# Probability transpose moved from the PE to VectorE 32×32 blocks and SBUF-to-SBUF DMA, with new query, mask and value layouts

A Trainium2 kernel in Tile, reviewed for correctness before it was run.

## The reference

~~~python
import numpy as np
import jax
import jax.numpy as jnp
def _softmax(x, axis=-1):
    return jax.nn.softmax(x, axis=axis)
def _gelu(x):
    return jax.nn.gelu(x, approximate=True)
def _silu(x):
    return jax.nn.silu(x)
def _sigmoid(x):
    return jax.nn.sigmoid(x)
def _layernorm(x, axis=-1, eps=1e-05):
    m = jnp.mean(x, axis=axis, keepdims=True)
    v = jnp.var(x, axis=axis, keepdims=True)
    return (x - m) / jnp.sqrt(v + eps)
def _scatter_add(tgt, idx, src, axis=0):
    return tgt.at[idx].add(src)
def _segment_sum(src, seg, n):
    return jax.ops.segment_sum(src, seg, n)
kernel_name = 'mk_seq_preln_d1_jaxref_r4_b99a35'
def setup_inputs(seed: int=0):
    np.random.seed(seed)
    _w = jnp.asarray
    def _L0_attn_setup():
        import jax, jax.numpy as jnp
        import numpy as np
        DIM, H, KV, HD, WIN = (256, 16, 4, 64, 128)
        EPS = 1e-06
        def rmsnorm(x, w, eps=EPS):
            return x * jax.lax.rsqrt(jnp.mean(x * x, axis=-1, keepdims=True) + eps) * w
        key = jax.random.key(seed)
        ks = jax.random.split(key, 7)
        B, T = (4, 512)
        s = 0.02
        return {'x': jax.random.normal(ks[0], (B, T, DIM), dtype=jnp.float32), 'wq': jax.random.normal(ks[1], (H * HD, DIM), dtype=jnp.float32) * s, 'wk': jax.random.normal(ks[2], (KV * HD, DIM), dtype=jnp.float32) * s, 'wv': jax.random.normal(ks[3], (KV * HD, DIM), dtype=jnp.float32) * s, 'wo': jax.random.normal(ks[4], (DIM, H * HD), dtype=jnp.float32) * s, 'q_norm_w': jnp.ones((HD,), dtype=jnp.float32), 'k_norm_w': jnp.ones((HD,), dtype=jnp.float32)}
    _L0_attn_in = _L0_attn_setup()
    def _L0_ffn_setup():
        import jax, jax.numpy as jnp
        import numpy as np
        key = jax.random.key(seed)
        ks = jax.random.split(key, 5)
        B, S, D_in, D_out, E, R = (4, 256, 256, 256, 8, 16)
        x = jax.random.normal(ks[0], (B, S, D_in), dtype=jnp.float32)
        weight = jax.random.normal(ks[1], (D_out, D_in), dtype=jnp.float32) / np.sqrt(D_in)
        gate_w = jax.random.normal(ks[2], (E, D_in), dtype=jnp.float32) / np.sqrt(D_in)
        lora_U = jax.random.normal(ks[3], (E, R, D_in), dtype=jnp.float32) / np.sqrt(D_in)
        lora_V = jax.random.normal(ks[4], (E, D_out, R), dtype=jnp.float32) / np.sqrt(R)
        return {'x': x, 'weight': weight, 'gate_w': gate_w, 'lora_U': lora_U, 'lora_V': lora_V}
    _L0_ffn_in = _L0_ffn_setup()
    _d = {'L0_attn_x': _L0_attn_in['x'], 'L0_attn_wq': _L0_attn_in['wq'], 'L0_attn_wk': _L0_attn_in['wk'], 'L0_attn_wv': _L0_attn_in['wv'], 'L0_attn_wo': _L0_attn_in['wo'], 'L0_attn_q_norm_w': _L0_attn_in['q_norm_w'], 'L0_attn_k_norm_w': _L0_attn_in['k_norm_w'], 'L0_ffn_weight': _L0_ffn_in['weight'], 'L0_ffn_gate_w': _L0_ffn_in['gate_w'], 'L0_ffn_lora_U': _L0_ffn_in['lora_U'], 'L0_ffn_lora_V': _L0_ffn_in['lora_V']}
    _x0 = _d['L0_attn_x']
    _d['L0_attn_x'] = jax.random.normal(jax.random.fold_in(jax.random.key(seed), 1), (32, 512, 256), dtype=_x0.dtype)
    del _x0
    return _d
def reference(L0_attn_x, L0_attn_wq, L0_attn_wk, L0_attn_wv, L0_attn_wo, L0_attn_q_norm_w, L0_attn_k_norm_w, L0_ffn_weight, L0_ffn_gate_w, L0_ffn_lora_U, L0_ffn_lora_V):
    def _L0_attn_ref(x, wq, wk, wv, wo, q_norm_w, k_norm_w):
        import jax, jax.numpy as jnp
        import numpy as np
        DIM, H, KV, HD, WIN = (256, 16, 4, 64, 128)
        EPS = 1e-06
        def rmsnorm(x, w, eps=EPS):
            return x * jax.lax.rsqrt(jnp.mean(x * x, axis=-1, keepdims=True) + eps) * w
        B, T, D = x.shape
        rep = H // KV
        q = (x @ wq.T).reshape(B, T, H, HD)
        k = (x @ wk.T).reshape(B, T, KV, HD)
        v = (x @ wv.T).reshape(B, T, KV, HD)
        q = rmsnorm(q, q_norm_w)
        k = rmsnorm(k, k_norm_w)
        k = jnp.repeat(k, rep, axis=2)
        v = jnp.repeat(v, rep, axis=2)
        scores = jnp.einsum('bqhd,bkhd->bhqk', q, k) / jnp.sqrt(jnp.float32(HD))
        i = jnp.arange(T)[:, None]
        j = jnp.arange(T)[None, :]
        mask = (i >= j) & (i - j < WIN)
        scores = jnp.where(mask, scores, -jnp.inf)
        attn = jax.nn.softmax(scores, axis=-1)
        y = jnp.einsum('bhqk,bkhd->bqhd', attn, v).reshape(B, T, H * HD)
        return y @ wo.T
    def _L0_ffn_ref(x, weight, gate_w, lora_U, lora_V):
        import jax, jax.numpy as jnp
        import numpy as np
        scaling = 1.0 / lora_U.shape[1]
        B, S, D_in = x.shape
        xt = x.reshape(-1, D_in)
        gate = jax.nn.softmax(xt @ gate_w.T, axis=-1)
        base = xt @ weight.T
        t = jnp.einsum('nh,erh->ner', xt, lora_U)
        lora = jnp.einsum('ne,eor,ner->no', gate, lora_V, t)
        out = base + scaling * lora
        return out.reshape(B, S, -1)
    x = L0_attn_x
    x = x + _L0_attn_ref(_layernorm(x, axis=-1), L0_attn_wq, L0_attn_wk, L0_attn_wv, L0_attn_wo, L0_attn_q_norm_w, L0_attn_k_norm_w)
    x = x + _L0_ffn_ref(_layernorm(x, axis=-1), L0_ffn_weight, L0_ffn_gate_w, L0_ffn_lora_U, L0_ffn_lora_V)
    return x
_drawn_inputs = setup_inputs
def setup_inputs(seed=0):
    import zlib
    import numpy as np
    out = dict(_drawn_inputs(seed))
    spreads = {'L0_attn_q_norm_w': (1.0, 0.6), 'L0_attn_k_norm_w': (1.0, 0.6)}
    factors = {'L0_ffn_gate_w': 3.823}
    for name, (base, spread) in spreads.items():
        noise = np.random.default_rng([zlib.crc32(name.encode()), seed]).standard_normal(out[name].shape)
        drawn = base * np.exp(spread * noise) if base else spread * noise
        out[name] = jnp.asarray(drawn.astype(out[name].dtype))
    for name, factor in factors.items():
        out[name] = (out[name] * factor).astype(out[name].dtype)
    return out
~~~

## The kernel before

This version passed the check below.

~~~python
from contextlib import ExitStack
import concourse.bass as bass
import concourse.tile as tile
from concourse import mybir
from concourse._compat import with_exitstack
from concourse.masks import make_identity
F32 = mybir.dt.float32
I32 = mybir.dt.int32
AF = mybir.ActivationFunctionType
ALU = mybir.AluOpType
AX = mybir.AxisListType
P = 128
D = 256
HD = 64
KV = 4
REP = 4
ND = D // P
NCH = KV * REP // 2
E = 8
R = 16
ER = E * R
LN_EPS = 1e-5
RMS_EPS = 1e-6
MASKED = -1e30
@with_exitstack
def tile_window_attn_lora_ffn(
    ctx: ExitStack,
    tc: tile.TileContext,
    x: bass.AP,
    wq: bass.AP,
    wkv: bass.AP,
    wo: bass.AP,
    norm_w: bass.AP,
    w_ug: bass.AP,
    w_base: bass.AP,
    w_v: bass.AP,
    out: bass.AP,
):
    nc = tc.nc
    B, T, _ = x.shape
    NT = T // P
    N = B * NT
    GP = KV // 2
    NH = KV * REP
    QD = NH * HD
    KD = KV * HD
    UG = ER + E
    H = P // 2
    const = ctx.enter_context(tc.tile_pool(name="const", bufs=1))
    seq = ctx.enter_context(tc.tile_pool(name="seq", bufs=3))
    att = ctx.enter_context(tc.tile_pool(name="att", bufs=3))
    ffn = ctx.enter_context(tc.tile_pool(name="ffn", bufs=3))
    small = ctx.enter_context(tc.tile_pool(name="small", bufs=4))
    ps_pair = ctx.enter_context(tc.tile_pool(name="ps_pair", bufs=3, space=bass.MemoryType.PSUM))
    ps_one = ctx.enter_context(tc.tile_pool(name="ps_one", bufs=2, space=bass.MemoryType.PSUM))
    def pair(name):
        return ps_pair.tile([P, 2, 512], F32, tag="pair", name=name)
    def bank(name):
        return ps_one.tile([P, 512], F32, tag="bank", name=name)
    class Seq:
        pass
    seqs = {}
    def load_x(b):
        if b < B:
            s = seqs[b] = Seq()
            s.x = seq.tile([P, NT, D], F32, tag="x", name=f"x_{b}", bufs=4)
            nc.sync.dma_start(s.x, x[b].rearrange("(t p) d -> p t d", p=P))
    load_x(0)
    wkv_sb = const.tile([P, ND, 2 * KD], F32, name="wkv_sb")
    nc.scalar.dma_start(wkv_sb, wkv.rearrange("(c p) f -> p c f", p=P))
    wq_sb = const.tile([P, ND, QD], F32, name="wq_sb")
    nc.scalar.dma_start(wq_sb, wq.rearrange("(c p) f -> p c f", p=P))
    nw_sb = const.tile([P, 2], F32, name="nw_sb")
    nc.scalar.dma_start(nw_sb, norm_w)
    load_x(1)
    wo_sb = const.tile([P, NCH, D], F32, name="wo_sb")
    nc.scalar.dma_start(wo_sb, wo.rearrange("(c p) f -> p c f", p=P))
    wf_sb = const.tile([P, ND, UG + D], F32, name="wf_sb")
    nc.scalar.dma_start(wf_sb[:, :, :UG], w_ug.rearrange("(c p) f -> p c f", p=P))
    nc.scalar.dma_start(wf_sb[:, :, UG:], w_base.rearrange("(c p) f -> p c f", p=P))
    wv_raw = const.tile([P, D], F32, name="wv_raw")
    nc.scalar.dma_start(wv_raw, w_v)
    ident = const.tile([P, P], F32, name="ident")
    make_identity(nc, ident)
    ones = const.tile([P, REP, P], F32, name="ones")
    nc.gpsimd.memset(ones, 1.0)
    over = const.tile([P, 2, 2, H], F32, name="over")
    for e, cmp in enumerate((ALU.is_ge, ALU.is_gt)):
        sign = 1 - 2 * e
        for hh in range(2):
            rows = slice(hh * H, (hh + 1) * H)
            nc.gpsimd.affine_select(
                out=over[rows, e], in_=ones[rows, 0:2, :H], compare_op=cmp, fill=0.0, base=0,
                pattern=[[0, 2], [-sign, H]], channel_multiplier=sign,
            )
    below = const.tile([P, 2, REP, P], F32, name="below")
    upto = const.tile([P, 2, REP, P], F32, name="upto")
    for half in range(2):
        nc.gpsimd.affine_select(
            out=below[:, half], in_=ones, compare_op=ALU.is_gt, fill=0.0, base=0,
            pattern=[[0, REP], [-1, P]], channel_multiplier=1,
        )
        nc.gpsimd.affine_select(
            out=upto[:, half], in_=ones, compare_op=ALU.is_ge, fill=0.0, base=0,
            pattern=[[0, REP], [1, P]], channel_multiplier=-1,
        )
    masked = const.tile([P, 2, H], F32, name="masked")
    nc.gpsimd.memset(masked, MASKED)
    minus_half = const.tile([P, NH + KV], F32, name="minus_half")
    nc.vector.memset(minus_half, -0.5)
    key_w = const.tile([P, 1], F32, name="key_w")
    nc.vector.tensor_scalar(key_w, nw_sb[:, 0:1], nw_sb[:, 1:2], HD**-0.5, ALU.mult, ALU.mult)
    wv_sb = const.tile([P, D], F32, name="wv_sb")
    nc.vector.tensor_scalar(wv_sb, wv_raw, 1.0 / R, None, ALU.mult)
    def rsqrt(o, v, n):
        nc.gpsimd.tensor_tensor(o, v, minus_half[:, :n], ALU.pow)
    class LayerNorm:
        def __init__(self, src, name):
            self.src, self.name = src, name
        def stats(self):
            st = small.tile([P, nc.vector.BN_STATS_DIM], F32, tag="ln_st", name=f"ln_st_{self.name}")
            nc.vector.bn_stats(st, self.src)
            self.mv = small.tile([P, nc.vector.BN_AGGR_DIM], F32, tag="ln_mv", name=f"ln_mv_{self.name}")
            nc.vector.bn_aggr(self.mv, st)
            ve = small.tile([P, 1], F32, tag="ln_ve", name=f"ln_ve_{self.name}")
            nc.vector.tensor_scalar(ve, self.mv[:, 1:2], LN_EPS, None, ALU.add)
            self.rs = small.tile([P, 1], F32, tag="ln_rs", name=f"ln_rs_{self.name}")
            rsqrt(self.rs, ve, 1)
        def apply(self, dst):
            nc.vector.tensor_scalar(dst, self.src, self.mv[:, 0:1], self.rs, ALU.subtract, ALU.mult)
    class Tile:
        def __init__(self, i):
            self.i = i
            self.b, self.t = divmod(i, NT)
            self.n = f"{self.b}_{self.t}"
            self.s = seqs[self.b]
            self.tok = slice(self.t * P, (self.t + 1) * P)
            self.S, self.sc, self.nmax, self.ex, self.den = {}, {}, {}, {}, {}
            self.own, self.before = {}, {}
        def ln1_stats(self):
            self.ln1 = LayerNorm(self.s.x[:, self.t, :], f"a{self.n}")
            self.ln1.stats()
        def ln1_apply(self):
            self.xn = ffn.tile([P, D], F32, tag="xn", name=f"xn_{self.n}", bufs=2)
            self.ln1.apply(self.xn)
        def xnT_pe(self):
            self.p_xnT = bank(f"xnT_ps_{self.n}")
            for c in range(ND):
                nc.tensor.transpose(
                    self.p_xnT[:, c * P : (c + 1) * P], self.xn[:, c * P : (c + 1) * P], ident
                )
        def xnT_copy(self):
            self.xnT = ffn.tile([P, ND, P], F32, tag="xnT", name=f"xnT_{self.n}", bufs=3)
            nc.scalar.copy(self.xnT.rearrange("p c t -> p (c t)"), self.p_xnT[:, : ND * P])
        def kv_pe(self):
            self.p_kv = bank(f"kv_ps_{self.n}")
            for c in range(ND):
                nc.tensor.matmul(
                    self.p_kv, self.xnT[:, c, :], wkv_sb[:, c, :], start=(c == 0), stop=(c == ND - 1)
                )
        def kv_copy(self):
            if self.t == 0:
                self.s.kv = seq.tile([P, NT, 2 * KD], F32, tag="kv", name=f"kv_{self.b}")
            nc.scalar.copy(self.s.kv[:, self.t, :], self.p_kv)
        def kv_squares(self):
            self.ksq = att.tile([P, KD], F32, tag="ksq", name=f"ksq_{self.n}", bufs=2)
            k = self.s.kv[:, self.t, :KD]
            nc.gpsimd.tensor_tensor(self.ksq, k, k, ALU.mult)
        def q_pe(self):
            self.p_q = pair(f"q_ps_{self.n}")
            for gp in range(GP):
                for c in range(ND):
                    nc.tensor.matmul(
                        self.p_q[:, gp, :], self.xnT[:, c, :], wq_sb[:, c, gp * 512 : (gp + 1) * 512],
                        start=(c == 0), stop=(c == ND - 1),
                    )
        def q_copy(self):
            self.q = att.tile([P, QD], F32, tag="q", name=f"q_{self.n}", bufs=2)
            nc.scalar.copy(self.q, self.p_q.rearrange("p g f -> p (g f)"))
        def q_squares(self):
            self.qsq = att.tile([P, QD], F32, tag="qsq", name=f"qsq_{self.n}", bufs=2)
            nc.gpsimd.tensor_tensor(self.qsq, self.q, self.q, ALU.mult)
        def qk_sums(self):
            ms = small.tile([P, NH + KV], F32, tag="ms", name=f"ms_{self.n}")
            nc.vector.tensor_reduce(
                ms[:, NH:], self.ksq.rearrange("p (g d) -> p g d", d=HD), AX.X, ALU.add
            )
            nc.vector.tensor_reduce(
                ms[:, :NH], self.qsq.rearrange("p (g d) -> p g d", d=HD), AX.X, ALU.add
            )
            self.ms = ms
            nc.vector.tensor_scalar(ms, ms, 1.0 / HD, RMS_EPS, ALU.mult, ALU.add)
        def qk_scale(self):
            rs = small.tile([P, NH + KV], F32, tag="rs", name=f"rs_{self.n}")
            rsqrt(rs, self.ms, NH + KV)
            self.rs = rs
        def qk_apply(self):
            self.kn = att.tile([P, KD], F32, tag="kn", name=f"kn_{self.n}", bufs=2)
            nc.gpsimd.tensor_tensor(
                self.kn.rearrange("p (g d) -> p g d", d=HD),
                self.s.kv[:, self.t, :KD].rearrange("p (g d) -> p g d", d=HD),
                self.rs[:, NH:].unsqueeze(2).to_broadcast([P, KV, HD]),
                ALU.mult,
            )
            self.qn = att.tile([P, QD], F32, tag="qn", name=f"qn_{self.n}", bufs=2)
            nc.gpsimd.tensor_tensor(
                self.qn.rearrange("p (g d) -> p g d", d=HD),
                self.q.rearrange("p (g d) -> p g d", d=HD),
                self.rs[:, :NH].unsqueeze(2).to_broadcast([P, NH, HD]),
                ALU.mult,
            )
        def qkT_pe(self):
            self.p_qT = pair(f"qT_ps_{self.n}")
            for c in range(NCH):
                gp, hh = divmod(c, REP)
                qT = self.p_qT[:, gp].rearrange("p (e h q) -> p h e q", e=2, h=REP)
                nc.tensor.transpose(
                    qT[:, hh], self.qn[:, c * P : (c + 1) * P], ident
                )
            self.p_kT = bank(f"kT_ps_{self.n}")
            for gp in range(GP):
                nc.tensor.transpose(
                    self.p_kT[:, gp * P : (gp + 1) * P], self.kn[:, gp * P : (gp + 1) * P], ident
                )
        def qT_copy(self):
            self.qT = att.tile([P, GP, 2, REP * H], F32, tag="qT", name=f"qT_{self.n}", bufs=2)
            nc.scalar.copy(
                self.qT.rearrange("p g e f -> p (g e f)"), self.p_qT.rearrange("p g f -> p (g f)")
            )
        def kT_copy(self):
            if self.t == 0:
                self.s.kT = seq.tile([P, GP, T], F32, tag="kT", name=f"kT_{self.b}", bufs=2)
            nc.vector.tensor_scalar(
                self.s.kT[:, :, self.tok],
                self.p_kT[:, : GP * P].rearrange("p (g t) -> p g t", g=GP),
                key_w, None, ALU.mult,
            )
        def scores_pe(self, gp):
            pss = [
                pair(f"s_ps_{self.n}_{gp}_{half}").rearrange("p a (h k) -> p (a h) k", k=2 * P)
                for half in range(2)
            ]
            for e in range(2):
                k0 = (self.t - 1) * P + e * H
                k1 = k0 + 3 * H
                o1 = 2 * P - e * H
                o0 = o1 - 3 * H
                if k0 < 0:
                    o0, k0 = o0 - k0, 0
                for hp in range(2):
                    for half in range(2):
                        rows = slice(half * HD, (half + 1) * HD)
                        nc.tensor.matmul(
                            pss[half][:, 2 * e + hp, o0:o1],
                            self.qT[rows, gp, e, hp * P : (hp + 1) * P],
                            self.s.kT[rows, gp, k0:k1],
                            start=True, stop=True,
                        )
            self.S[gp] = pss
        def scores_copy(self, gp):
            self.sc_flat = att.tile([P, 8 * P + P], F32, tag="sc", name=f"sc_{self.n}_{gp}", bufs=2)
            sc = self.sc_flat[:, : 8 * P].rearrange("p (a h k) -> p a h k", a=2, k=P)
            if self.t == 0:
                nc.gpsimd.memset(sc[:, :, 0:2, :], MASKED)
            e0 = 2 if self.t == 0 else 0
            for half in range(2):
                nc.scalar.copy(sc[:, half, e0:], self.S[gp][half][:, e0:, H : H + P])
            self.sc[gp] = sc
        def scores_merge(self, gp):
            sc = self.sc[gp]
            for half in range(2):
                S = self.S[gp][half].rearrange("p h k -> p (h k)")
                src = S[:, 3 * H : 13 * H].rearrange("p (e v s) -> p e v s", e=2, s=H)[:, :, 0::4, :]
                o = half * 8 * H
                dst = self.sc_flat[:, o : o + 10 * H]
                dst = dst.rearrange("p (e v s) -> p e v s", e=2, s=H)[:, :, 0:3:2, :]
                if self.t > 0:
                    nc.vector.copy_predicated(dst, over.bitcast(I32), src)
                else:
                    nc.vector.copy_predicated(dst[:, 0], over[:, 0].bitcast(I32), src[:, 0])
                    nc.vector.copy_predicated(dst[:, 1], over[:, 1].bitcast(I32), masked)
            nmax = small.tile([P, 2, REP], F32, tag="nmax", name=f"nmax_{self.n}_{gp}")
            nc.vector.tensor_reduce(nmax, sc, AX.X, ALU.max, negate=True)
            self.nmax[gp] = nmax
        def exps(self, gp, half):
            if half == 0:
                self.ex[gp] = att.tile([P, 2, REP, P], F32, tag="ex", name=f"ex_{self.n}_{gp}", bufs=3)
                self.den[gp] = small.tile([P, 2, REP], F32, tag="den", name=f"den_{self.n}_{gp}")
            for hh in range(REP):
                nc.scalar.activation(
                    self.ex[gp][:, half, hh, :], self.sc[gp][:, half, hh, :], AF.Exp,
                    bias=self.nmax[gp][:, half, hh : hh + 1],
                    accum_out=self.den[gp][:, half, hh : hh + 1],
                )
        def probs(self, gp):
            rden = small.tile([P, 2, REP], F32, tag="rden", name=f"rden_{self.n}_{gp}")
            nc.vector.reciprocal(rden, self.den[gp])
            ex = self.ex[gp].rearrange("p a h k -> p (a h) k")
            nc.gpsimd.tensor_tensor(
                ex, ex,
                rden.rearrange("p a h -> p (a h)").unsqueeze(2).to_broadcast([P, 2 * REP, P]),
                ALU.mult,
            )
        def probsT_pe(self, gp):
            self.p_pT = pair(f"pT_ps_{self.n}_{gp}")
            pT = self.p_pT.rearrange("p a (x h e q) -> p a e x h q", x=2, h=2, e=2)
            for half in range(2):
                for u in range(REP):
                    e, hp = divmod(u, 2)
                    nc.tensor.transpose(pT[:, half, e, hp], self.ex[gp][:, half, u, :], ident)
        def probsT_split(self, gp):
            ptv = self.p_pT.rearrange("p a f -> p (a f)")
            if self.t > 0:
                before = att.tile([P, 2, REP * P], F32, tag="before", name=f"before_{self.n}_{gp}", bufs=4)
                nc.vector.tensor_tensor(
                    before.rearrange("p a f -> p (a f)"), ptv,
                    below.rearrange("p a h q -> p (a h q)"), ALU.mult,
                )
                self.before[gp] = before
            own = att.tile([P, 2, REP * P], F32, tag="own", name=f"own_{self.n}_{gp}", bufs=4)
            if self.t > 0:
                nc.vector.tensor_tensor(
                    own.rearrange("p a f -> p (a f)"), ptv,
                    upto.rearrange("p a h q -> p (a h q)"), ALU.mult,
                )
            else:
                nc.vector.tensor_copy(own.rearrange("p a f -> p (a f)"), ptv)
            self.own[gp] = own
        def values_pe(self):
            self.p_y = pair(f"y_ps_{self.n}")
            for gp in range(GP):
                parts = [(self.t, self.own[gp])]
                if self.t > 0:
                    parts.insert(0, (self.t - 1, self.before[gp]))
                for n, (t, w) in enumerate(parts):
                    for half in range(2):
                        v0 = (KV + 2 * gp + half) * HD
                        nc.tensor.matmul(
                            self.p_y[half * HD : (half + 1) * HD, gp, :],
                            self.s.kv[:, t, v0 : v0 + HD],
                            w[:, half, :],
                            start=(n == 0), stop=(n == len(parts) - 1),
                        )
        def values_copy(self):
            self.yT = ffn.tile([P, GP, REP * P], F32, tag="yT", name=f"yT_{self.n}", bufs=2)
            nc.scalar.copy(
                self.yT.rearrange("p g f -> p (g f)"), self.p_y.rearrange("p g f -> p (g f)")
            )
        def out_pe(self):
            self.p_o = bank(f"o_ps_{self.n}")
            for c in range(NCH):
                gp, hh = divmod(c, REP)
                nc.tensor.matmul(
                    self.p_o[:, :D], self.yT[:, gp, hh * P : (hh + 1) * P], wo_sb[:, c, :],
                    start=(c == 0), stop=(c == NCH - 1),
                )
        def out_add(self):
            self.h = ffn.tile([P, D], F32, tag="h", name=f"h_{self.n}")
            nc.vector.tensor_tensor(self.h, self.p_o[:, :D], self.s.x[:, self.t, :], ALU.add)
            self.ln2 = LayerNorm(self.h, f"f{self.n}")
            self.ln2.stats()
        def ln2_apply(self):
            self.hn = ffn.tile([P, D], F32, tag="hn", name=f"hn_{self.n}", bufs=2)
            self.ln2.apply(self.hn)
        def hT_pe(self):
            self.p_hT = bank(f"hT_ps_{self.n}")
            for c in range(ND):
                nc.tensor.transpose(
                    self.p_hT[:, c * P : (c + 1) * P], self.hn[:, c * P : (c + 1) * P], ident
                )
        def hT_copy(self):
            self.hT = ffn.tile([P, ND, P], F32, tag="hT", name=f"hT_{self.n}", bufs=2)
            nc.scalar.copy(self.hT.rearrange("p c t -> p (c t)"), self.p_hT[:, : ND * P])
        def ffn_pe(self):
            self.p_f = bank(f"f_ps_{self.n}")
            for c in range(ND):
                nc.tensor.matmul(
                    self.p_f[:, : UG + D], self.hT[:, c, :], wf_sb[:, c, :],
                    start=(c == 0), stop=(c == ND - 1),
                )
        def gate_max(self):
            self.gmax = small.tile([P, 1], F32, tag="gmax", name=f"gmax_{self.n}")
            nc.vector.tensor_reduce(self.gmax, self.p_f[:, ER:UG], AX.X, ALU.max, negate=True)
        def gate_exp(self):
            self.g = small.tile([P, E], F32, tag="g", name=f"g_{self.n}")
            self.gden = small.tile([P, 1], F32, tag="gden", name=f"gden_{self.n}")
            nc.scalar.activation(
                self.g, self.p_f[:, ER:UG], AF.Exp, bias=self.gmax, accum_out=self.gden
            )
        def gate_mul(self):
            rden = small.tile([P, 1], F32, tag="grden", name=f"grden_{self.n}")
            nc.vector.reciprocal(rden, self.gden)
            self.u = ffn.tile([P, E, R], F32, tag="u", name=f"u_{self.n}", bufs=2)
            nc.vector.scalar_tensor_tensor(
                self.u,
                self.p_f[:, :ER].rearrange("p (e r) -> p e r", r=R),
                rden,
                self.g.unsqueeze(2).to_broadcast([P, E, R]),
                ALU.mult,
                ALU.mult,
            )
        def uT_pe(self):
            self.p_uT = bank(f"uT_ps_{self.n}")
            nc.tensor.transpose(self.p_uT[:, :P], self.u.rearrange("p e r -> p (e r)"), ident)
        def uT_copy(self):
            self.uT = ffn.tile([P, P], F32, tag="uT", name=f"uT_{self.n}", bufs=2)
            nc.scalar.copy(self.uT, self.p_uT[:, :P])
        def lora_pe(self):
            nc.tensor.matmul(
                self.p_f[:, UG : UG + D], self.uT, wv_sb, start=False, stop=True,
                skip_group_check=True,
            )
        def store(self):
            res = ffn.tile([P, D], F32, tag="res", name=f"res_{self.n}")
            nc.vector.tensor_tensor(res, self.p_f[:, UG : UG + D], self.h, ALU.add)
            nc.sync.dma_start(out[self.b, self.tok, :], res)
    tiles = {}
    class Nothing:
        def __getattr__(self, name):
            return lambda *args: None
    nothing = Nothing()
    def at(i):
        return tiles[i] if 0 <= i < N else nothing
    def slot(i):
        j = i + 4
        if 0 <= j < N:
            if j % NT == 0:
                load_x(j // NT + 2)
            tiles[j] = Tile(j)
        at(i).scores_pe(0)
        at(i - 3).lora_pe()
        at(i - 1).probs(1)
        at(i).scores_copy(0)
        at(i).scores_merge(0)
        at(i - 3).store()
        at(i + 3).xnT_pe()
        at(i + 3).xnT_copy()
        at(i - 2).out_pe()
        at(i).exps(0, 0)
        at(i - 2).out_add()
        at(i + 1).qk_sums()
        at(i + 1).qk_scale()
        at(i - 1).probsT_pe(1)
        at(i - 1).probsT_split(1)
        at(i - 2).ln2_apply()
        at(i + 1).qk_apply()
        at(i).exps(0, 1)
        at(i + 2).kv_pe()
        at(i + 2).kv_copy()
        at(i - 1).values_pe()
        at(i).probs(0)
        at(i + 4).ln1_stats()
        at(i + 2).kv_squares()
        at(i - 2).hT_pe()
        at(i - 2).hT_copy()
        at(i - 1).values_copy()
        at(i).scores_pe(1)
        at(i + 4).ln1_apply()
        at(i).scores_copy(1)
        at(i + 1).qkT_pe()
        at(i + 1).qT_copy()
        at(i).scores_merge(1)
        at(i + 1).kT_copy()
        at(i - 2).ffn_pe()
        at(i - 2).gate_max()
        at(i - 2).gate_exp()
        at(i - 2).gate_mul()
        at(i).exps(1, 0)
        at(i + 2).q_pe()
        at(i + 2).q_copy()
        at(i + 2).q_squares()
        at(i - 2).uT_pe()
        at(i - 2).uT_copy()
        at(i).probsT_pe(0)
        at(i).probsT_split(0)
        at(i).exps(1, 1)
    with tc.manual_schedule(engines={mybir.EngineType.PE}):
        for i in range(-4, N + 3):
            slot(i)
_INS = ["x", "wq", "wkv", "wo", "norm_w", "w_ug", "w_base", "w_v"]
_OUTS = [((32, 512, 256), "float32")]
def kernel(**inputs):
    import numpy as np
    import concourse.bacc as bacc
    from concourse.bass_utils import run_bass_kernel_spmd
    a = {k: np.asarray(v) for k, v in inputs.items()}
    pairs = KV // 2
    wq = a["L0_attn_wq"].reshape(pairs, 2, REP, HD, D).transpose(4, 0, 2, 1, 3).reshape(D, -1)
    wo = a["L0_attn_wo"].reshape(D, pairs, 2, REP, HD).transpose(1, 3, 2, 4, 0).reshape(-1, D)
    laid = {
        "x": a["L0_attn_x"],
        "wq": wq,
        "wkv": np.concatenate([a["L0_attn_wk"].T, a["L0_attn_wv"].T], axis=1),
        "wo": wo,
        "norm_w": np.stack(
            [np.tile(a["L0_attn_q_norm_w"], 2), np.tile(a["L0_attn_k_norm_w"], 2)], axis=1
        ),
        "w_ug": np.concatenate(
            [a["L0_ffn_lora_U"].reshape(ER, D).T, a["L0_ffn_gate_w"].T], axis=1
        ),
        "w_base": a["L0_ffn_weight"].T,
        "w_v": a["L0_ffn_lora_V"].transpose(0, 2, 1).reshape(ER, D),
    }
    nc = bacc.Bacc("TRN2", target_bir_lowering=False, num_devices=1)
    arrays, args = {}, []
    for name in _INS:
        v = np.ascontiguousarray(laid[name])
        arrays[f"in_{name}_dram"] = v
        args.append(
            nc.dram_tensor(
                f"in_{name}_dram", v.shape, mybir.dt.from_np(v.dtype), kind="ExternalInput"
            ).ap()
        )
    for i, (shape, dtype) in enumerate(_OUTS):
        dt = mybir.dt.from_np(np.dtype(dtype))
        args.append(nc.dram_tensor(f"out_{i}_dram", shape, dt, kind="ExternalOutput").ap())
    with tile.TileContext(nc) as tc:
        tile_window_attn_lora_ffn(tc, *args)
    r = run_bass_kernel_spmd(nc, [arrays], core_ids=[0])
    return np.asarray(r.results[0]["out_0_dram"])
~~~

## The change

The change takes the probability transposes off the PE and out of PSUM. VectorE transposes 32×32 blocks, and four DMAs per head group gather each 32-key block onto its own partitions. Queries are reordered as (c h q) within each 64-query half so the blocks land in a usable order, and `values_copy` restores the normal order. The own/previous split becomes one mask: the full weights multiply the tile's own V, and the weights with k > q multiply `vd`, the previous V minus the own V.

~~~diff
--- before.py
+++ after.py
@@ -45,8 +45,10 @@
     QD = NH * HD
     KD = KV * HD
     UG = ER + E
     H = P // 2
+    BL = 32
+    NB = P // BL
     const = ctx.enter_context(tc.tile_pool(name="const", bufs=1))
     seq = ctx.enter_context(tc.tile_pool(name="seq", bufs=3))
     att = ctx.enter_context(tc.tile_pool(name="att", bufs=3))
     ffn = ctx.enter_context(tc.tile_pool(name="ffn", bufs=3))
@@ -86,25 +88,27 @@
     nc.gpsimd.memset(ones, 1.0)
     over = const.tile([P, 2, 2, H], F32, name="over")
     for e, cmp in enumerate((ALU.is_ge, ALU.is_gt)):
         sign = 1 - 2 * e
+        for c in range(2):
+            for hh in range(2):
+                r0 = c * H + hh * BL
+                rows = slice(r0, r0 + BL)
+                nc.gpsimd.affine_select(
+                    out=over[rows, e], in_=ones[rows, 0:2, :H], compare_op=cmp, fill=0.0,
+                    base=sign * c * BL, pattern=[[0, 2], [-sign, H]], channel_multiplier=sign,
+                )
+    below = const.tile([P, NB, 8 * BL], F32, name="below")
+    bview = below.rearrange("p b (a e x q) -> p b a e x q", a=2, e=2, x=2)
+    for c in range(2):
         for hh in range(2):
-            rows = slice(hh * H, (hh + 1) * H)
-            nc.gpsimd.affine_select(
-                out=over[rows, e], in_=ones[rows, 0:2, :H], compare_op=cmp, fill=0.0, base=0,
-                pattern=[[0, 2], [-sign, H]], channel_multiplier=sign,
-            )
-    below = const.tile([P, 2, REP, P], F32, name="below")
-    upto = const.tile([P, 2, REP, P], F32, name="upto")
-    for half in range(2):
-        nc.gpsimd.affine_select(
-            out=below[:, half], in_=ones, compare_op=ALU.is_gt, fill=0.0, base=0,
-            pattern=[[0, REP], [-1, P]], channel_multiplier=1,
-        )
-        nc.gpsimd.affine_select(
-            out=upto[:, half], in_=ones, compare_op=ALU.is_ge, fill=0.0, base=0,
-            pattern=[[0, REP], [1, P]], channel_multiplier=-1,
-        )
+            for e in range(2):
+                for half in range(2):
+                    nc.gpsimd.affine_select(
+                        out=bview[:, 2 * c + hh, half, e], in_=ones[:, 0:2, :BL],
+                        compare_op=ALU.is_gt, fill=0.0, base=-(e * H + c * BL),
+                        pattern=[[0, 2], [-1, BL]], channel_multiplier=1,
+                    )
     masked = const.tile([P, 2, H], F32, name="masked")
     nc.gpsimd.memset(masked, MASKED)
     minus_half = const.tile([P, NH + KV], F32, name="minus_half")
     nc.vector.memset(minus_half, -0.5)
@@ -135,9 +139,9 @@
             self.n = f"{self.b}_{self.t}"
             self.s = seqs[self.b]
             self.tok = slice(self.t * P, (self.t + 1) * P)
             self.S, self.sc, self.nmax, self.ex, self.den = {}, {}, {}, {}, {}
-            self.own, self.before = {}, {}
+            self.tr, self.pT, self.before = {}, {}, {}
         def ln1_stats(self):
             self.ln1 = LayerNorm(self.s.x[:, self.t, :], f"a{self.n}")
             self.ln1.stats()
         def ln1_apply(self):
@@ -212,11 +216,11 @@
         def qkT_pe(self):
             self.p_qT = pair(f"qT_ps_{self.n}")
             for c in range(NCH):
                 gp, hh = divmod(c, REP)
-                qT = self.p_qT[:, gp].rearrange("p (e h q) -> p h e q", e=2, h=REP)
+                qT = self.p_qT[:, gp].rearrange("p (e x c h q) -> p x h e c q", e=2, x=2, c=2, h=2)
                 nc.tensor.transpose(
-                    qT[:, hh], self.qn[:, c * P : (c + 1) * P], ident
+                    qT[:, hh // 2, hh % 2], self.qn[:, c * P : (c + 1) * P], ident
                 )
             self.p_kT = bank(f"kT_ps_{self.n}")
             for gp in range(GP):
                 nc.tensor.transpose(
@@ -300,53 +304,54 @@
                 ex, ex,
                 rden.rearrange("p a h -> p (a h)").unsqueeze(2).to_broadcast([P, 2 * REP, P]),
                 ALU.mult,
             )
-        def probsT_pe(self, gp):
-            self.p_pT = pair(f"pT_ps_{self.n}_{gp}")
-            pT = self.p_pT.rearrange("p a (x h e q) -> p a e x h q", x=2, h=2, e=2)
-            for half in range(2):
-                for u in range(REP):
-                    e, hp = divmod(u, 2)
-                    nc.tensor.transpose(pT[:, half, e, hp], self.ex[gp][:, half, u, :], ident)
-        def probsT_split(self, gp):
-            ptv = self.p_pT.rearrange("p a f -> p (a f)")
+        def probs_blocks(self, gp):
+            self.tr[gp] = att.tile([P, NB, 8 * BL], F32, tag="tr", name=f"tr_{self.n}_{gp}", bufs=2)
+            nc.vector.transpose(
+                self.tr[gp].rearrange("p b (u q) -> p u b q", q=BL),
+                self.ex[gp].rearrange("p a u (b k) -> p (a u) b k", k=BL),
+            )
+        def probs_move(self, gp):
+            self.pT[gp] = att.tile([P, NB, 8 * BL], F32, tag="pT", name=f"pT_{self.n}_{gp}", bufs=4)
+            for b in range(NB):
+                nc.sync.dma_start(
+                    self.pT[gp][b * BL : (b + 1) * BL],
+                    self.tr[gp][:, b, :].rearrange("(c k) f -> k c f", k=BL),
+                )
+        def probs_split(self, gp):
             if self.t > 0:
-                before = att.tile([P, 2, REP * P], F32, tag="before", name=f"before_{self.n}_{gp}", bufs=4)
-                nc.vector.tensor_tensor(
-                    before.rearrange("p a f -> p (a f)"), ptv,
-                    below.rearrange("p a h q -> p (a h q)"), ALU.mult,
-                )
+                before = att.tile([P, NB, 8 * BL], F32, tag="before", name=f"before_{self.n}_{gp}", bufs=4)
+                nc.vector.tensor_tensor(before, self.pT[gp], below, ALU.mult)
                 self.before[gp] = before
-            own = att.tile([P, 2, REP * P], F32, tag="own", name=f"own_{self.n}_{gp}", bufs=4)
+        def v_diff(self):
             if self.t > 0:
-                nc.vector.tensor_tensor(
-                    own.rearrange("p a f -> p (a f)"), ptv,
-                    upto.rearrange("p a h q -> p (a h q)"), ALU.mult,
-                )
-            else:
-                nc.vector.tensor_copy(own.rearrange("p a f -> p (a f)"), ptv)
-            self.own[gp] = own
+                self.vd = att.tile([P, KD], F32, tag="vd", name=f"vd_{self.n}")
+                nc.gpsimd.tensor_tensor(
+                    self.vd, self.s.kv[:, self.t - 1, KD:], self.s.kv[:, self.t, KD:], ALU.subtract
+                )
         def values_pe(self):
             self.p_y = pair(f"y_ps_{self.n}")
             for gp in range(GP):
-                parts = [(self.t, self.own[gp])]
+                parts = [(self.s.kv[:, self.t, KD:], self.pT[gp])]
                 if self.t > 0:
-                    parts.insert(0, (self.t - 1, self.before[gp]))
-                for n, (t, w) in enumerate(parts):
+                    parts.append((self.vd, self.before[gp]))
+                for n, (v, w) in enumerate(parts):
                     for half in range(2):
-                        v0 = (KV + 2 * gp + half) * HD
+                        v0 = (2 * gp + half) * HD
                         nc.tensor.matmul(
                             self.p_y[half * HD : (half + 1) * HD, gp, :],
-                            self.s.kv[:, t, v0 : v0 + HD],
-                            w[:, half, :],
+                            v[:, v0 : v0 + HD],
+                            w[:, :, half * 4 * BL : (half + 1) * 4 * BL],
                             start=(n == 0), stop=(n == len(parts) - 1),
                         )
         def values_copy(self):
             self.yT = ffn.tile([P, GP, REP * P], F32, tag="yT", name=f"yT_{self.n}", bufs=2)
-            nc.scalar.copy(
-                self.yT.rearrange("p g f -> p (g f)"), self.p_y.rearrange("p g f -> p (g f)")
-            )
+            for gp in range(GP):
+                nc.scalar.copy(
+                    self.yT[:, gp].rearrange("p (x w c q) -> p c w x q", x=2, w=4, c=2),
+                    self.p_y[:, gp].rearrange("p (c w x q) -> p c w x q", c=2, w=4, x=2),
+                )
         def out_pe(self):
             self.p_o = bank(f"o_ps_{self.n}")
             for c in range(NCH):
                 gp, hh = divmod(c, REP)
@@ -429,8 +434,10 @@
             tiles[j] = Tile(j)
         at(i).scores_pe(0)
         at(i - 3).lora_pe()
         at(i - 1).probs(1)
+        at(i - 1).probs_blocks(1)
+        at(i - 1).probs_move(1)
         at(i).scores_copy(0)
         at(i).scores_merge(0)
         at(i - 3).store()
         at(i + 3).xnT_pe()
@@ -439,17 +446,19 @@
         at(i).exps(0, 0)
         at(i - 2).out_add()
         at(i + 1).qk_sums()
         at(i + 1).qk_scale()
-        at(i - 1).probsT_pe(1)
-        at(i - 1).probsT_split(1)
+        at(i - 1).probs_split(1)
         at(i - 2).ln2_apply()
         at(i + 1).qk_apply()
         at(i).exps(0, 1)
         at(i + 2).kv_pe()
         at(i + 2).kv_copy()
         at(i - 1).values_pe()
         at(i).probs(0)
+        at(i).probs_blocks(0)
+        at(i).probs_move(0)
+        at(i).v_diff()
         at(i + 4).ln1_stats()
         at(i + 2).kv_squares()
         at(i - 2).hT_pe()
         at(i - 2).hT_copy()
@@ -470,10 +479,9 @@
         at(i + 2).q_copy()
         at(i + 2).q_squares()
         at(i - 2).uT_pe()
         at(i - 2).uT_copy()
-        at(i).probsT_pe(0)
-        at(i).probsT_split(0)
+        at(i).probs_split(0)
         at(i).exps(1, 1)
     with tc.manual_schedule(engines={mybir.EngineType.PE}):
         for i in range(-4, N + 3):
             slot(i)
~~~

## The check

The check is the build for the chip, then a run in the instruction-level simulator with its race detector on. The run must end, and the outputs must be finite and agree with the reference within bounds. The ways it can end:

A. it passes
B. a data race: two accesses to the same memory (SBUF, PSUM or DRAM) that nothing orders, a PSUM bank conflict among them
C. a semaphore race: a wait that different increments can meet, or an increment or clear that is not ordered with a wait and can change what the wait sees
D. deadlock or hang: instructions wait on each other for ever, whether the build finds the cycle, the simulator stops, or the run times out
E. NaN or inf turns up in an output or on the way
F. wrong values: finite, but they differ from the reference by more than the check allows
G. a read of memory that was never written or still holds another tile's data, or an access out of bounds
H. the build refuses the kernel: no space, an operand or instruction that the hardware rules do not allow, or a check of the builder such as low-precision accumulation
I. the chip stops the program with an error

## The review, before the run

**Layout.** The query partition is now c·64 + h·32 + q, for query e·64 + c·32 + q and head 2x + h. `qT[:, hh // 2, hh % 2]` walks (e, c, q), which is query order, with three free dims. The `over` selects start at 0/32/64/96 with 32 rows and compute sign·(32c + ql − s), which is right. After the block transpose, tr[32g+k, b, (a u q)] holds ex[32g+q, a, u, 32b+k]. The intended move gives pT[32b+k, g, (a e x q)]. `below` keeps k > 64e + 32c + q, which matches. The PSUM columns are (c h e x q), and `values_copy` writes (x h e c q), which is what `out_pe` slices. Safe.

**Numerics.** p·v_own + p·[k>q]·(v_prev − v_own) is the same sum as before. For t = 0 the masked slots have exp = 0, so the own term alone is right. Safe.

**PSUM.** `pair` still holds 3×2 banks and `bank` 2. The two accumulation groups in each bank of `p_y` sit on different quadrants, as before. Safe.

**Reuse and order.** `tr` has 2 buffers, and its four DMA reads hold each slot until they finish. `pT` and `before` have 4 buffers, for two head groups over about two slots. `vd` has 3, is written in slot i and read in slot i+1. kv(i) is written in slot i−2. Dependencies are tracked per tile, with no hand-written semaphores. The chain GpSimd, VectorE, DMA, VectorE, PE is acyclic, and `values_pe` keeps its place in the PE order. No deadlock found.

**SBUF space, bytes per partition:**
- const: 33,948 raw. With `nw_sb`, `minus_half` and `key_w` padded to 32-byte multiples, 34,016.
- seq: 16,384 + 24,576 + 8,192 = 49,152.
- att: ksq 2,048, q 8,192, qsq 8,192, kn 2,048, qn 8,192, qT 8,192, sc 9,216, ex 12,288, tr 8,192, pT 16,384, before 16,384, vd 3,072. Sum 102,400.
- ffn: 25,600.
- small: 13 tags × 4 buffers. `ms` and `rs` pad to 96 and the other eleven to 32, giving 2,176.

The total is 213,344. The Trainium skill's SBUF page leaves about 208 KiB, or 212,992, after the DMA-descriptor scratch. This is 352 bytes over. The old version had `upto` (4,096) but neither `tr` (8,192) nor `vd` (3,072), so it came to 206,176 and fitted. Without padding the new total is 212,460 and would just fit, so the verdict rests on the 32-byte rounding of the many small tiles. `vd` takes the pool's default of three buffers; two would bring it back under.

**The DMA source.** `self.tr[gp][:, b, :].rearrange("(c k) f -> k c f", k=BL)` has partition step 1 in dim 0 and a step of 32 whole partitions in dim 1. The Trainium skill's DMA page gives this form as mis-addressed: partitions come from dim 0 only, and later steps run inside the row. A `tr` row is 4,096 bytes, so c = 1 reads 128 KiB further along the same partition, and c = 2 lies 256 KiB away, beyond it. A builder check would refuse this. A faithful simulator would read out of bounds or foreign bytes. Flat addressing would give the right data.

**Other operand shapes.** `values_copy` writes (c w x q) with steps 32, 64, 256, 1, which do not merge. That is four free dims on a ScalarE copy, at the edge of the operand encoding. The fp32 VectorE transpose has three free dims on its output.

Least trust goes to the SBUF budget after `tr` and `vd`, then to the partition-stepping DMA source. Both point first to a refusal at build.

A 0.16, B 0.02, C 0.01, D 0.02, E 0.02, F 0.06, G 0.09, H 0.61, I 0.01

Forecast: H

## The result

The version was refused by the build.

~~~text
ValueError: Not enough space for pool "small" with 2.125 kb per partition, max_allocated=0 in MemoryType.SB. There was 1.625 kb per partition left
  Pool allocated at kernel.py:55
  line 526, in kernel: tile_window_attn_lora_ffn(tc, *args)
~~~

## Why

The build ran out of SBUF while placing the pool `small`. Line 55 of the changed file is the line that opens `small`, the last of the five SBUF pools. `small` itself did not change. The growth is in `att`, which had already taken the room.

The per-partition arithmetic, with every slot rounded up to 32 bytes:

- `const` 34,016, `seq` 49,152, `att` 102,400 and `ffn` 25,600 bytes make 211,168.
- `small` has thirteen tags in four buffers each. `ms` and `rs` hold 20 floats, 80 bytes, rounded to 96. The other eleven round to 32. That is (2·96 + 11·32)·4 = 2,176 bytes, exactly the "2.125 kb per partition" of the message.
- The message says 1.625 kb was left, which is 1,664 bytes. The pool is therefore short by 512 bytes.

By the same count, the version before came to 206,176 bytes. The change moves it as follows:

- `upto` is gone: −4,096.
- `own` (four buffers of 4,096) is replaced by `pT` (four buffers of 4,096): 0.
- `before` and `below` keep their sizes: 0.
- `tr`, `[P, NB, 8 * BL]` with `bufs=2`, is new: +8,192.
- `vd`, `[P, KD]`, is new and has no `bufs`, so it takes the default of three from `tc.tile_pool(name="att", bufs=3)`: +3,072.

The net is +7,168 bytes. The message implies 211,168 + 1,664 = 212,832 bytes for all pools, so the old version had 6,656 spare. 7,168 − 6,656 is again the 512 that is missing.

The old code kept transposed weights in PSUM until the mask products, or for t = 0 a copy, wrote them to SBUF. The new path has two SBUF stages, `tr` and `pT`, before the mask product. The removed PSUM use gives no SBUF back.

No repair is shown. One small repair costs no buffering. After the change, `ones` is read only as `ones[rows, 0:2, :H]` and `ones[:, 0:2, :BL]`, yet it is still `[P, REP, P]`, 2,048 bytes. Declared as `[P, 2, H]` it needs 512, which frees 1,536 and leaves 1,024 spare (not run).

Alternatively, `bufs=2` on `vd` frees 1,024 and leaves 512 (not run). In each slot `at(i - 1).values_pe()` precedes `at(i).v_diff()`, so two buffers do not hold the order back. By this count either cures the space fault rather than hiding it.

The new layouts in `qkT_pe`, `over`, `values_copy` and the matmul operands have nothing to do with this message.

The evidence leaves three things open:

- 212,832 is 160 bytes below the 212,992 that 208 KiB would give. What takes them is not shown, nor is the meaning of `max_allocated=0`.
- The DMA source `rearrange("(c k) f -> k c f", k=BL)` is untested. The figure of 2,176 needs all thirteen tags, including `grden` from `gate_mul`. That is traced for tile 0 in slot 2, after `probs_move(0)` for tile 0 in slot 0. So the call that builds the DMA was evidently accepted, but later build stages and the simulator never judged it.
- Whether the kernel would pass once it fits is therefore not known.

## On a chip

Nothing reaches a chip, since the build stops before there is a program. The limit is not only a checker's rule: the Trainium skill's SBUF page gives 224 KiB per partition on trn2, less 16 KiB for the DMA-descriptor scratch. With the 32-byte rounding the 213,344 bytes would fit the physical memory but run past the roughly 208 KiB outside that scratch. The tiles' raw sizes, 212,460 bytes, would just stay inside it, so the overrun comes from the allocator's rounding.

Space alone would not make the kernel right there.

## The review in hindsight

The forecast and the cause were right. The deciding step was the full count of every pool with padding, ending in "The total is 213,344" against about 208 KiB, together with the remark that `vd` takes the pool's default of three buffers. Its 2,176 bytes for `small` match the message exactly, which also confirms the 32-byte rounding on which it said the verdict rested.

Two points were less exact. It took the whole 212,992 bytes as available and so found the kernel 352 over, where the message gives 512. The 160 bytes of difference could not be read from the code.

It also wrote of the partition-stepping DMA source, beside two other ways it might behave, that "A builder check would refuse this" and that both doubts "point first to a refusal at build". That was assumed. Tags traced after the first `probs_move` are in the size the tool reports, so the call was evidently accepted. Whether anything later in the build would refuse it remains unknown.

## What to carry to other kernels

When a change moves work from PSUM to SBUF, or adds a staging tile between two engines, add up every SBUF pool again: the size of each tag, rounded to 32 bytes, times its buffers. A tile without `bufs` takes the pool's default, so a small helper can cost three times its size. The pool named in the message is the one that no longer fits, not necessarily the one that grew. After masks or temporaries are removed, look for helper tiles that are now larger than their remaining reads need.
